# A change to a kernel

A Trainium2 kernel in Tile for eight cores. Each change is traced through the code before it is run; then its result is given, and at the end why.

## The inputs

From the reference program:

~~~python
kernel_name = 'mk_decoder_postln_d1_seqx_r8_79860c'
~~~

The reference program's inputs, by name, type and shape, before any split over the cores:

~~~text
x: bfloat16 [16, 56, 512]
ctx_4096: bfloat16 [16, 1500, 512]
L0_attn_norm_w: bfloat16 [512]
L0_attn_in_proj_w: bfloat16 [18560, 512]
L0_attn_conv_w: bfloat16 [10240, 4]
L0_attn_conv_b: bfloat16 [10240]
L0_attn_dt_bias: bfloat16 [128]
L0_attn_A_log: bfloat16 [128]
L0_attn_Dp: bfloat16 [128]
L0_attn_gnorm_w: bfloat16 [8192]
L0_attn_out_proj_w: bfloat16 [512, 8192]
L0_ffn_W_base: bfloat16 [512, 512]
L0_ffn_b_base: bfloat16 [512]
L0_ffn_W_router: bfloat16 [8, 512]
L0_ffn_lora_A: bfloat16 [8, 16, 512]
L0_ffn_lora_B: bfloat16 [8, 512, 16]
~~~

## The kernel

This version passes the check below.

~~~python
from concourse import bass, mybir
AF = mybir.ActivationFunctionType
OP = mybir.AluOpType
AX = mybir.AxisListType
ET = mybir.EngineType
bf = mybir.dt.bfloat16
f32 = mybir.dt.float32
GROUPS = [list(range(8))]
EPS = 1e-5
LNEXP = "natural_log_exp_and_others"
def input_shard_spec():
    return {}
def kernel(tc, ins, outs):
    nc = tc.nc
    V, A, G, T, SY = nc.vector, nc.scalar, nc.gpsimd, nc.tensor, nc.sync
    ins = {k: v[tuple(slice(None) for _ in v.shape)] for k, v in ins.items()}
    x = ins["x"]
    ctx = ins["ctx_4096"]
    W = ins["L0_attn_in_proj_w"]
    out = outs[0]
    with (
        tc.tile_pool(name="const", bufs=1) as cp,
        tc.tile_pool(name="work", bufs=2) as wp,
        tc.tile_pool(name="psum", bufs=8, space=bass.MemoryType.PSUM) as pp,
        tc.manual_schedule(engines={ET.PE, ET.Activation, ET.DVE, ET.Pool, ET.SP}),
    ):
        def ps(shape, dt=f32, name="ps"):
            return pp.tile(shape, dt, name=name, tag="ps")
        ones = cp.tile([128, 512], bf, name="ones")
        V.memset(ones[:], 1.0)
        ident = cp.tile([128, 128], bf, name="ident")
        G.memset(ident[:], 0.0)
        U = cp.tile([112, 112], bf, name="U")
        V.memset(U[:], 1.0)
        mCB = cp.tile([112, 112], bf, name="mCB")
        V.memset(mCB[:], 1.0)
        epsc = cp.tile([128, 1], f32, name="epsc")
        V.memset(epsc[:], EPS)
        nhalf = cp.tile([128, 1], f32, name="nhalf")
        V.memset(nhalf[:], -0.5)
        erow = cp.tile([1, 184], f32, name="erow")
        V.memset(erow[:, 0:128], 1.0)
        V.memset(erow[:, 128:184], EPS)
        onesd = cp.tile([128, 128], bf, name="onesd")
        V.memset(onesd[:], 1.0 / 512)
        nX = 6
        Xs = [cp.tile([128, 8, 60], bf, name=f"X{i}") for i in range(nX)]
        for t in Xs:
            V.memset(t[:, :, 0:4], 0.0)
        def warm(n):
            junk = ps([128, 512])
            for _ in range(n):
                T.matmul(junk[:], lhsT=ones[:, 0:128], rhs=ones[:], start=True, stop=True)
        warm(9)
        nw = cp.tile([128, 4], bf, name="nw")
        A.dma_start(out=nw[:], in_=ins["L0_attn_norm_w"].rearrange("(k p) -> p k", p=128))
        xT = [cp.tile([128, 4, 448], bf, name=f"xT{h}") for h in range(2)]
        xn = cp.tile([128, 4, 448], bf, name="xn")
        def load_xT(h):
            SY.dma_start_transpose(out=xT[h][:], in_=x[8 * h : 8 * h + 8].rearrange("b s d -> (b s) d"))
        load_xT(0)
        load_xT(1)
        A.preload_act_table_set(LNEXP)
        pida = nc.scalar.partition_id()
        wdn = cp.tile([16, 512], bf, name="wdn")
        A.dma_start(out=wdn[:], in_=W[bass.ds(pida * 16 + 18432, 16), :])
        Wdt = cp.tile([128, 4, 16], bf, name="Wdt")
        pid = nc.sync.partition_id()
        def loadT(name, row0, n):
            t = cp.tile([128, 4, n], bf, name=name)
            SY.dma_start_transpose(out=t[:], in_=W[bass.ds(row0, n), :])
            return t
        WB = loadT("WB", pid * 128 + 16384, 128)
        WC = loadT("WC", pid * 128 + 17408, 128)
        Wh = [loadT("Wh0", pid * 1024 + 8192, 256)]
        Wg = [loadT("Wg0", pid * 1024, 256)]
        for q in range(1, 4):
            Wh.append(loadT(f"Wh{q}", pid * 1024 + 8192 + 256 * q, 256))
            Wg.append(loadT(f"Wg{q}", pid * 1024 + 256 * q, 256))
        WoT = cp.tile([128, 8, 512], bf, name="WoT")
        SY.dma_start_transpose(out=WoT[:], in_=ins["L0_attn_out_proj_w"][:, bass.ds(pid * 1024, 1024)])
        KT = [cp.tile([128, 4, 1504], bf, name=f"KT{h}") for h in range(2)]
        KTt = [cp.tile([128, 4, 16], bf, name=f"KTt{h}") for h in range(2)]
        Mraw = cp.tile([128, 4 * 1792], bf, name="Mraw")
        M = [Mraw[0:112, q * 1792 : (q + 1) * 1792].rearrange("p (a i) -> p a i", a=16) for q in range(4)]
        VV0 = cp.tile([128, 2, 6, 512], bf, name="VV0")
        VV = [VV0[:], Mraw[:, 0:6144].rearrange("p (g c d) -> p g c d", g=2, c=6)]
        xo = cp.tile([128, 512], bf, name="xo")
        RA = cp.tile([128, 4, 144], bf, name="RA")
        WbT = cp.tile([128, 4, 512], bf, name="WbT")
        LB = cp.tile([128, 512], bf, name="LB")
        for h in range(2):
            src = ctx[bass.ds(pid + 8 * h, 1)].rearrange("o s d -> (o s) d")
            SY.dma_start_transpose(out=KT[h][:, :, 0:1488], in_=src[0:1488, :])
            SY.dma_start_transpose(out=KTt[h][:], in_=src[1484:1500, :])
        SY.dma_start_transpose(out=RA[:, :, 0:128], in_=ins["L0_ffn_lora_A"].rearrange("e r d -> (e r) d"))
        SY.dma_start_transpose(out=WbT[:], in_=ins["L0_ffn_W_base"][:, :])
        G.affine_select(out=ident[:], in_=ident[:], pattern=[[-1, 128]], compare_op=OP.not_equal, fill=1.0, base=0, channel_multiplier=1)
        G.affine_select(out=mCB[:], in_=mCB[:], pattern=[[1, 112]], compare_op=OP.is_ge, fill=0.0, base=0, channel_multiplier=-1)
        G.affine_select(out=mCB[:, 56:112], in_=mCB[:, 56:112], pattern=[[0, 56]], compare_op=OP.is_ge, fill=0.0, base=-56, channel_multiplier=1)
        G.affine_select(out=U[:], in_=U[:], pattern=[[-1, 112]], compare_op=OP.is_gt, fill=0.0, base=0, channel_multiplier=1)
        G.affine_select(out=U[:, 0:56], in_=U[:, 0:56], pattern=[[0, 56]], compare_op=OP.is_ge, fill=0.0, base=55, channel_multiplier=-1)
        pidg = nc.gpsimd.partition_id()
        cw = cp.tile([128, 10, 4], bf, name="cw")
        cb = cp.tile([128, 10], bf, name="cb")
        cwd, cbd = ins["L0_attn_conv_w"], ins["L0_attn_conv_b"]
        alog = cp.tile([112, 16], bf, name="alog")
        G.dma_start(out=alog[:], in_=ins["L0_attn_A_log"][bass.ds(pidg * 16, 16)].unsqueeze(0).to_broadcast([112, 16]))
        dtb = cp.tile([112, 16], bf, name="dtb")
        G.dma_start(out=dtb[:], in_=ins["L0_attn_dt_bias"][bass.ds(pidg * 16, 16)].unsqueeze(0).to_broadcast([112, 16]))
        for j, base in ((8, 8192), (9, 9216)):
            G.dma_start(out=cw[:, j, :], in_=cwd[bass.ds(pidg * 128 + base, 128), :])
        diag = [cp.tile([128, 4, 128], bf, name=f"diag{j}") for j in range(10)]
        def mk_diag(eng, j):
            eng.tensor_tensor(
                out=diag[j][:],
                in0=ident[:].unsqueeze(1).to_broadcast([128, 4, 128]),
                in1=cw[:, j, :].unsqueeze(2).to_broadcast([128, 4, 128]),
                op=OP.mult,
            )
        nwf = cp.tile([128, 4], f32, name="nwf")
        cwf = cp.tile([128, 10, 4], f32, name="cwf")
        cbf = cp.tile([128, 10], f32, name="cbf")
        gwf = cp.tile([128, 8], f32, name="gwf")
        dpf = cp.tile([128, 8], f32, name="dpf")
        triX = cp.tile([112, 56, 16], bf, name="triX")
        ident2 = cp.tile([128, 128], bf, name="ident2")
        Aneg = cp.tile([112, 16], f32, name="Aneg")
        SI = cp.tile([128, 64], bf, name="SI")
        SIf = cp.tile([128, 64], f32, name="SIf")
        SW = cp.tile([128, 128], f32, name="SW")
        bb = cp.tile([1, 512], bf, name="bb")
        dt = [cp.tile([112, 4, 16], f32, name=f"dt{h}") for h in range(2)]
        rsb = [cp.tile([128, 448], f32, name=f"rsb{h}") for h in range(2)]
        L = cp.tile([112, 4, 16, 56], bf, name="L")
        OC = ((0, 3), (3, 4))
        send = [cp.tile([128, 8, b - a, 56], bf, name=f"send{j}") for j, (a, b) in enumerate(OC)]
        recvs = [[cp.tile([128, 8, b - a, 56], bf, name=f"recv{h}{j}") for j, (a, b) in enumerate(OC)] for h in range(2)]
        hT = xT
        s2 = cp.tile([128, 4, 448], bf, name="s2")
        am1 = [t[0:112, 2 * i : 2 * i + 2, :].rearrange("p a b -> p (a b)").rearrange("p (i a) -> p i a", a=16) for t in (xn, s2) for i in range(2)]
        s2b = Mraw[:].rearrange("p (d t) -> p d t", d=4)[:, :, 896:1344]
        sqs = (s2[:], s2b)
        rp = {}
        def rms_mm(h):
            rp[h] = ps([128, 448])
            for d in range(4):
                T.matmul(rp[h][:], lhsT=ones[:, 0:128], rhs=sqs[h][:, d, :], start=d == 0, stop=d == 3)
        def rms_act(h):
            A.activation(out=rsb[h][:], in_=rp[h][:], func=AF.Ln, scale=1.0 / 512, bias=epsc[:])
            A.activation(out=rsb[h][:], in_=rsb[h][:], func=AF.Exp, scale=-0.5)
        def dt_mm(src):
            p = ps([112, 4, 16])
            for q in range(4):
                for d in range(4):
                    T.matmul(p[:, q, :], lhsT=src[:, d, q * 112 : q * 112 + 112], rhs=Wdt[:, d, :], start=d == 0, stop=d == 3)
            return p
        def dts_a(h, p, rst=None):
            z = wp.tile([112, 4, 16], f32, name="z")
            if rst is not None:
                V.tensor_tensor(out=z[:], in0=p[:], in1=rst[:].unsqueeze(2).to_broadcast([112, 4, 16]), op=OP.mult)
                V.tensor_tensor(out=z[:], in0=z[:], in1=dtb[:].unsqueeze(1).to_broadcast([112, 4, 16]), op=OP.add)
            else:
                V.tensor_tensor(out=z[:], in0=p[:], in1=dtb[:].unsqueeze(1).to_broadcast([112, 4, 16]), op=OP.add)
            az = wp.tile([112, 4, 16], f32, name="az")
            V.scalar_tensor_tensor(out=az[:], in0=z[:], scalar=-1.0, in1=z[:], op0=OP.mult, op1=OP.max)
            A.activation(out=az[:], in_=az[:], func=AF.Exp, scale=-1.0)
            A.activation(out=az[:], in_=az[:], func=AF.Ln, bias=1.0)
            return z, az
        def dts_b(h, z, az):
            V.scalar_tensor_tensor(out=dt[h][:], in0=z[:], scalar=0.0, in1=az[:], op0=OP.max, op1=OP.add)
            aa = wp.tile([112, 4, 16], bf, name="aa")
            V.tensor_tensor(out=aa[:], in0=dt[h][:], in1=Aneg[:].unsqueeze(1).to_broadcast([112, 4, 16]), op=OP.mult)
            return aa
        def seg(q, aa, eng, am=None):
            if am is None:
                am = Mraw[0:112, q * 1792 : q * 1792 + 896].rearrange("p (i a) -> p i a", a=16)
            eng.tensor_tensor(
                out=am,
                in0=aa[:, q, :].unsqueeze(1).to_broadcast([112, 56, 16]),
                in1=triX[:],
                op=OP.mult,
            )
            return am
        def seg_exp(q, am):
            for e in range(2):
                p = ps([112, 8, 56])
                T.matmul(p[:], lhsT=U[:], rhs=am.rearrange("p i a -> p a i")[:, e * 8 : e * 8 + 8, :], start=True, stop=True)
                A.activation(out=L[:, q, e * 8 : e * 8 + 8, :], in_=p[:], func=AF.Exp)
        st = {}
        xctr = [0]
        actr = [0]
        def wsel(kind):
            if kind == "B":
                return WB, 0, 8
            if kind == "C":
                return WC, 0, 9
            return Wh[kind // 2], (kind % 2) * 128, kind
        def proj(src, w, c0):
            p = ps([128, 448])
            for d in range(4):
                T.matmul(p[:], lhsT=w[:, d, c0 : c0 + 128], rhs=src[:, d, :], start=d == 0, stop=d == 3)
            return p
        def s_proj_mm(it, raw=False):
            h, kind = it
            w, c0, j = wsel(kind)
            st[it] = {"p": proj(xn if raw else hT[h], w, c0)}
        def s_proj_ev(it, raw=False):
            h, kind = it
            p = st[it].pop("p")
            X = Xs[xctr[0] % nX]
            xctr[0] += 1
            src = p[:].rearrange("p (b t) -> p b t", b=8)
            if raw:
                V.tensor_tensor(out=X[:, :, 4:60], in0=src, in1=rsb[0][:].rearrange("p (b t) -> p b t", b=8), op=OP.mult)
            else:
                A.copy(out=X[:, :, 4:60], in_=src)
            st[it]["X"] = X
            if it in DVE_CONV:
                t = (x1, z2)[actr[0] % 2][:, 0:448]
                actr[0] += 1
                acc = t.rearrange("p (b t) -> p b t", b=8)
                if it != (1, 0):
                    A.activation(out=acc, in_=X[:, :, 1:57], func=AF.Copy, scale=cwf[:, wsel(kind)[2], 0:1])
                st[it]["acc"] = acc, t
        def s_proj(it, raw=False):
            s_proj_mm(it, raw)
            s_proj_ev(it, raw)
        def s_conv(it):
            h, kind = it
            _, _, j = wsel(kind)
            X = st[it]["X"]
            if it in DVE_CONV:
                acc, accf = st[it].pop("acc")
                if it == (1, 0):
                    V.tensor_scalar(out=acc, in0=X[:, :, 1:57], scalar1=cwf[:, j, 0:1], scalar2=None, op0=OP.mult)
                for i in range(1, 4):
                    V.scalar_tensor_tensor(out=acc, in0=X[:, :, 1 + i : 57 + i], scalar=cwf[:, j, i : i + 1], in1=acc, op0=OP.mult, op1=OP.add)
                src = accf
            else:
                pc = ps([128, 448])
                for i in range(4):
                    T.matmul(pc[:].rearrange("p (b t) -> p b t", b=8), lhsT=diag[j][:, i, :], rhs=X[:, :, 1 + i : 57 + i], start=i == 0, stop=i == 3)
                src = pc[:]
            st[it]["pc"] = src
        def s_silu(it):
            h, kind = it
            j = wsel(kind)[2]
            hid = wp.tile([128, 448], bf, name="hid", bufs=7)
            A.activation(out=hid[:], in_=st[it].pop("pc"), func=AF.Silu, bias=cbf[:, j : j + 1])
            st[it]["hid"] = hid
        def s_gate(it):
            h, k = it
            pg = proj(hT[h], Wg[k // 2], (k % 2) * 128)
            sg = wp.tile([128, 448], bf, name="sg", bufs=6)
            A.activation(out=sg[:], in_=pg[:], func=AF.Silu)
            st[it]["sg"] = sg
        def s_tr(it):
            h, k = it
            hid = st[it]["hid"]
            pt = ps([112, 4, 128], bf)
            for q in range(4):
                T.transpose(pt[:, q, :], hid[:, q * 112 : q * 112 + 112], ident[:])
            hd = wp.tile([112, 4, 2, 64], bf, name="hd", bufs=5)
            V.tensor_tensor(
                out=hd[:],
                in0=pt[:].rearrange("p q (a b) -> p q a b", a=2),
                in1=dt[h][:, :, 2 * k : 2 * k + 2].unsqueeze(3).to_broadcast([112, 4, 2, 64]),
                op=OP.mult,
            )
            st[it]["hd"] = hd
        def s_Y(it, sq_eng=None, yy_eng=None, late=False):
            h, k = it
            s = st[it]
            py = ps([128, 448])
            for q in range(4):
                for e in range(2):
                    T.matmul(py[64 * e : 64 * e + 64, q * 112 : q * 112 + 112], lhsT=s["hd"][:, q, e, :], rhs=M[q][:, 2 * k + e, :], start=True, stop=True)
            y1 = wp.tile([128, 448], bf, name="y1", bufs=3)
            V.scalar_tensor_tensor(out=y1[:], in0=s["hid"][:], scalar=dpf[:, k : k + 1], in1=py[:], op0=OP.mult, op1=OP.add)
            yy = wp.tile([128, 448], bf, name="yy", bufs=11)
            (yy_eng or V).tensor_tensor(out=yy[:], in0=y1[:], in1=s["sg"][:], op=OP.mult)
            sq = wp.tile([128, 448], bf, name="sq", bufs=5)
            s["yy"], s["sq"] = yy, sq
            if not late:
                s_sq(it, sq_eng)
        def s_sq(it, sq_eng=None):
            h, k = it
            yy, sq = st[it]["yy"], st[it]["sq"]
            if sq_eng is None:
                A.activation(out=sq[:], in_=yy[:], func=AF.Square)
            else:
                sq_eng.tensor_tensor(out=sq[:], in0=yy[:], in1=yy[:], op=OP.mult)
            if k % 2 and k < 7:
                G.tensor_tensor(out=sq[:], in0=sq[:], in1=st[(h, k - 1)]["sq"][:], op=OP.add)
            if k == 3:
                G.tensor_tensor(out=sq[:], in0=sq[:], in1=st[(h, 1)]["sq"][:], op=OP.add)
        pss = {}
        def s_ss(it):
            h, k = it
            if k < 3 or k == 4:
                return
            if k == 3:
                pss[h] = ps([128, 448])
            T.matmul(pss[h][:], lhsT=ones[:, 0:128], rhs=st[it]["sq"][:], start=k == 3, stop=k == 7)
        def cbM(h):
            Bt, Ct = st[(h, "B")]["hid"], st[(h, "C")]["hid"]
            p = ps([112, 4, 112])
            cbm = wp.tile([112, 4, 112], bf, name="cbm", bufs=1)
            for q in range(4):
                T.matmul(p[:, q, :], lhsT=Bt[:, q * 112 : q * 112 + 112], rhs=Ct[:, q * 112 : q * 112 + 112], start=True, stop=True)
            V.tensor_tensor(out=cbm[:], in0=p[:], in1=mCB[:].unsqueeze(1).to_broadcast([112, 4, 112]), op=OP.mult)
            st[(h, "cbm")] = cbm
        def mkM(h, q, eng):
            cbm = st[(h, "cbm")]
            eng.tensor_tensor(
                out=M[q].rearrange("p a (b i) -> p a b i", b=2),
                in0=L[:, q].unsqueeze(2).to_broadcast([112, 16, 2, 56]),
                in1=cbm[:, q].rearrange("p (b i) -> p b i", b=2).unsqueeze(1).to_broadcast([112, 16, 2, 56]),
                op=OP.mult,
            )
        def gnorm(h):
            rs = rsb[h]
            A.activation(out=rs[:], in_=pss[h][:], func=AF.Ln, scale=1.0 / 1024, bias=epsc[:])
            A.activation(out=rs[:], in_=rs[:], func=AF.Exp, scale=-0.5)
            return rs
        def outp(h, po, oc, ks):
            for k in ks:
                T.matmul(po[:], lhsT=WoT[:, k, oc * 128 : oc * 128 + 128], rhs=st[(h, k)]["yy"][:], start=k == 0, stop=k == 7)
        def evac_out(h, po, oc, rs, eng):
            eng.tensor_tensor(
                out=send[oc // 3][:, :, oc % 3, :],
                in0=po[:].rearrange("p (s t) -> p s t", s=8),
                in1=rs[:].rearrange("p (s t) -> p s t", s=8),
                op=OP.mult,
            )
        def out_a2a(h, pos, rs, mid=None):
            flat = lambda t: t[:].rearrange("p r o t -> p r (o t)")
            with tc.collective(replica_groups=GROUPS, shared_outs=[flat(t) for t in recvs[h]], sems=2) as cc:
                for oc in range(4):
                    mid(oc) if mid else outp(h, pos[oc], oc, [7])
                    evac_out(h, pos[oc], oc, rs, V)
                    if oc > 1:
                        j = oc - 2
                        cc.remote_dma_broadcast_einops(flat(recvs[h][j]), flat(send[j]), remote_sem=cc.sems[j], rearrange="R P S F -> S P R F")
                for j in range(2):
                    cc.wait_inc(cc.sems[j], 16, acquire=[flat(recvs[h][j])])
        x2b = cp.tile([128, 512], bf, name="x2b")
        x1 = cp.tile([128, 512], f32, name="x1")
        z2 = cp.tile([128, 512], f32, name="z2")
        zt = [cp.tile([128, 4, 56 * (b - a)], f32, name=f"zt{j}") for j, (a, b) in enumerate(OC)]
        Pt = [cp.tile([128, 768], bf, name=f"P{h}") for h in range(2)]
        qTs = [cp.tile([128, 4, 64], bf, name=f"qT{h}") for h in range(2)]
        qlo = [cp.tile([128, 4, 64], bf, name=f"qlo{h}") for h in range(2)]
        jt = {}
        def norm(dst, src, mv, r, n, lo=0):
            V.tensor_scalar(out=dst, in0=src, scalar1=mv[lo : lo + n, 0:1], scalar2=r[lo : lo + n], op0=OP.subtract, op1=OP.mult)
        def at_sum(j):
            r = recvs[0][j][:].rearrange("p r o t -> p r (o t)")
            t = zt[j]
            G.tensor_tensor(out=t[:], in0=r[:, 0:4], in1=r[:, 4:8], op=OP.add)
            G.tensor_tensor(out=t[:, 0:2], in0=t[:, 0:2], in1=t[:, 2:4], op=OP.add)
            G.tensor_tensor(out=t[:, 0], in0=t[:, 0], in1=t[:, 1], op=OP.add)
        def at_ln_z(h, j):
            lo = 64 * h
            a, b = OC[j]
            if (h, "z") not in jt:
                zb = wp.tile([128, 4, 56], bf, name="zb", bufs=1)
                zs = wp.tile([128, 4, 56], bf, name="zs", bufs=1)
                jt[h, "z"] = [None, None], zb, zs
            zl, zb, zs = jt[h, "z"]
            z = ps([128, b - a, 56])
            r = recvs[h][j]
            def resid(start, stop):
                for d in range(a, b):
                    T.matmul(z[:, d - a, :], lhsT=xo[lo : lo + 56, d * 128 : d * 128 + 128], rhs=ident2[lo : lo + 56, lo : lo + 56], start=start, stop=stop, skip_group_check=True)
            if h == 0:
                resid(True, True)
                zf = zt[j][:, 0].rearrange("p (o t) -> p o t", o=b - a)
                V.tensor_tensor(out=zf, in0=zf, in1=z[:], op=OP.add)
            else:
                for R in range(8):
                    T.matmul(z[:], lhsT=ident[:], rhs=r[:, R], start=R == 0, stop=R == 7)
                    if R == 0:
                        resid(False, False)
                zf = z[:]
            V.tensor_copy(out=zb[:, a:b], in_=zf)
            V.tensor_tensor(out=zs[:, a:b], in0=zb[:, a:b], in1=zb[:, a:b], op=OP.mult)
            zl[j] = zf
        def at_ln_s(h, ds=range(4)):
            z, zb, zs = jt[h, "z"]
            if (h, "p") not in jt:
                jt[h, "p"] = p = [ps([128, 56]) for _ in range(2)]
                T.matmul(p[1][:], lhsT=erow[:, 0:128], rhs=erow[:, 128:184], start=True, stop=False)
            p = jt[h, "p"]
            for d in ds:
                T.matmul(p[0][:], lhsT=onesd[:], rhs=zb[:, d], start=d == 0, stop=d == 3)
                T.matmul(p[1][:], lhsT=onesd[:], rhs=zs[:, d], start=False, stop=d == 3)
        def at_ln_v(h):
            z, zb, zs = jt[h, "z"]
            p = jt[h, "p"]
            mean = wp.tile([128, 56], f32, name="mean")
            V.tensor_copy(out=mean[:], in_=p[0][:])
            m2 = wp.tile([128, 56], f32, name="m2")
            V.tensor_tensor(out=m2[:], in0=mean[:], in1=mean[:], op=OP.mult)
            V.tensor_tensor(out=m2[:], in0=p[1][:], in1=m2[:], op=OP.subtract)
            dd = wp.tile([128, 4, 56], f32, name="dd")
            for j, (a, b) in enumerate(OC):
                V.tensor_tensor(out=dd[:, a:b], in0=z[j], in1=mean[:].unsqueeze(1).to_broadcast([128, b - a, 56]), op=OP.subtract)
            jt[h, "ln"] = dd, m2
        def at_ln_b(h):
            dd, m2 = jt[h, "ln"]
            A.activation(out=m2[:], in_=m2[:], func=AF.Ln)
            A.activation(out=m2[:], in_=m2[:], func=AF.Exp, scale=-0.5)
            V.tensor_tensor(out=qTs[h][:, :, 0:56], in0=dd[:], in1=m2[:].unsqueeze(1).to_broadcast([128, 4, 56]), op=OP.mult)
        def at_x1(h):
            lo = 64 * h
            dd, m2 = jt[h, "ln"]
            G.tensor_tensor(out=dd[:], in0=dd[:], in1=m2[:].unsqueeze(1).to_broadcast([128, 4, 56]), op=OP.mult)
            G.tensor_tensor(out=qlo[h][:, :, 0:56], in0=dd[:], in1=qTs[h][:, :, 0:56], op=OP.subtract)
        def at_x1t(h):
            lo = 64 * h
            p = ps([128, 512])
            for d in range(4):
                for i, src in enumerate((qTs[h], qlo[h])):
                    T.matmul(p[lo : lo + 64, d * 128 : d * 128 + 128], lhsT=src[:, d, :], rhs=ident[:], start=i == 0, stop=i == 1)
            jt[h, "x1p"] = p
        def at_x1v(h):
            lo = 64 * h
            A.copy(out=x1[lo : lo + 64, :], in_=jt[h, "x1p"][lo : lo + 64, :])
        CH = ((0, 512), (512, 750))
        def at_score_mm(h):
            qT = qTs[h]
            S = [ps([128, b - a]) for a, b in CH]
            for c, (a, b) in enumerate(CH):
                for d in range(4):
                    for g in range(2):
                        T.matmul(S[c][64 * g : 64 * g + 64, :], lhsT=qT[:, d, :], rhs=KT[h][:, d, g * 750 + a : g * 750 + b], start=d == 0, stop=d == 3)
            jt[h, "S"] = S
        def at_softmax(h):
            S = jt[h, "S"]
            nmx = wp.tile([128, 2], f32, name="mx")
            for c in range(2):
                V.tensor_reduce(out=nmx[:, c : c + 1], in_=S[c][:], axis=AX.X, op=OP.max, negate=True)
            nm = wp.tile([128, 1], f32, name="nm")
            V.tensor_tensor(out=nm[:], in0=nmx[:, 0:1], in1=nmx[:, 1:2], op=OP.min)
            P = Pt[h]
            ss = wp.tile([128, 2], f32, name="ss")
            for c, (a, b) in enumerate(CH):
                A.activation(out=P[:, a:b], in_=S[c][:], func=AF.Exp, bias=nm[:], accum_out=ss[:, c : c + 1])
            jt[h] = (P, ss, nm)
        def at_f(h):
            P, ss, nm = jt[h]
            pm = ps([128, 1])
            T.matmul(pm[:], lhsT=SW[:], rhs=nm[:], start=True, stop=True)
            mm = wp.tile([128, 1], f32, name="mm")
            V.scalar_tensor_tensor(out=mm[:], in0=pm[:], scalar=nm[:], in1=nm[:], op0=OP.min, op1=OP.subtract)
            f = wp.tile([128, 1], f32, name="f")
            A.activation(out=f[:], in_=mm[:], func=AF.Exp)
            jt[h] = (P, ss, f)
        def at_pt(h):
            P, ss, f = jt[h]
            PTa = wp.tile([128, 4, 128], bf, name="PTa")
            PTb = wp.tile([128, 2, 128], bf, name="PTb")
            for a, b in ((0, 4), (4, 6)):
                pt = ps([128, b - a, 128], bf)
                for c in range(a, b):
                    T.transpose(pt[:, c - a, :], P[:, c * 128 : c * 128 + 128], ident[:])
                (V.tensor_copy if a == 0 and h == 1 else A.copy)(out=(PTa if a == 0 else PTb)[:], in_=pt[:])
            jt[h] = ([PTa[:, c] if c < 4 else PTb[:, c - 4] for c in range(6)], ss, f)
        def at_tot(h):
            PT, ss, f = jt[h]
            lo = 64 * h
            fs = wp.tile([128, 1], f32, name="fs")
            V.scalar_tensor_tensor(out=fs[:], in0=ss[:, 0:1], scalar=ss[:, 1:2], in1=f[:], op0=OP.add, op1=OP.mult)
            if "Z" not in jt:
                jt["Z"], jt["tot"] = [ps([128, 256]) for _ in range(2)], ps([128, 1])
            T.matmul(jt["tot"][lo : lo + 64, :], lhsT=SIf[:], rhs=fs[:], start=True, stop=True)
        def at_pv(h, j):
            PT, ss, f = jt[h]
            Oc = wp.tile([128, 256], bf, name=f"Oc{j}")
            O = ps([128, 256])
            for c in range(6):
                for g in range(2):
                    T.matmul(O[64 * g : 64 * g + 64, :], lhsT=PT[c][:, 64 * g : 64 * g + 64], rhs=VV[h][:, g, c, j * 256 : j * 256 + 256], start=c == 0, stop=c == 5)
            if j == 0:
                A.mul(out=Oc[:], in_=O[:], mul=f[:])
            else:
                if h == 1:
                    jt["rS"] = wp.tile([128, 1], f32, name="rS")
                    V.reciprocal(out=jt["rS"][:], in_=jt["tot"][:])
                V.tensor_scalar(out=Oc[:], in0=O[:], scalar1=f[:], scalar2=None, op0=OP.mult)
            jt[h, "Oc", j] = Oc
        def at_z(h, j):
            lo = 64 * h
            T.matmul(jt["Z"][j][lo : lo + 64, :], lhsT=SI[:], rhs=jt[h, "Oc", j][:], start=True, stop=True)
        def rstd(mv):
            r = wp.tile([128, 1], f32, name="brs")
            A.activation(out=r[:], in_=mv[:, 1:2], func=AF.Ln, bias=epsc[:])
            A.activation(out=r[:], in_=r[:], func=AF.Exp, scale=-0.5)
            return r
        def ffn():
            Z, tot = jt["Z"], jt["tot"]
            H2 = [slice(0, 256), slice(256, 512)]
            rS = jt["rS"]
            s6 = wp.tile([128, 2, 6], f32, name="bst")
            mv = wp.tile([128, 2], f32, name="bmv")
            for j in range(2):
                V.scalar_tensor_tensor(out=z2[:, H2[j]], in0=Z[j][:], scalar=rS[:], in1=x1[:, H2[j]], op0=OP.mult, op1=OP.add)
            for j in range(2):
                V.bn_stats(out=s6[:, j], in_=z2[:, H2[j]])
            V.bn_aggr(out=mv[:], in_=s6[:])
            rr = rstd(mv)
            xT2 = [wp.tile([128, 2, 128], bf, name=f"x2T{j}", bufs=1) for j in range(2)]
            for j in range(2):
                norm(x2b[:, H2[j]], z2[:, H2[j]], mv, rr, 128)
                p = ps([128, 2, 128], bf)
                for d in range(2):
                    T.transpose(p[:, d, :], x2b[:, (2 * j + d) * 128 : (2 * j + d) * 128 + 128], ident[:])
                (A.copy if j == 0 else V.tensor_copy)(out=xT2[j][:], in_=p[:])
            x2 = x1
            norm(x2[:], z2[:], mv, rr, 128)
            HR = ps([128, 8])
            for d in range(4):
                T.matmul(HR[:], lhsT=xT2[d // 2][:, d % 2, :], rhs=RA[:, d, 128:136], start=d == 0, stop=d == 3)
            HT = ps([128, 128])
            for d in range(4):
                T.matmul(HT[:], lhsT=RA[:, d, 0:128], rhs=xT2[d // 2][:, d % 2, :], start=d == 0, stop=d == 3)
            F = [ps([128, 256]) for _ in range(2)]
            def base(j):
                T.matmul(F[j][:], lhsT=ones[0:1, 0:128], rhs=bb[:, H2[j]], start=True, stop=False)
                for d in range(4):
                    T.matmul(F[j][:], lhsT=xT2[d // 2][:, d % 2, :], rhs=WbT[:, d, H2[j]], start=False, stop=d == 3)
            def res(j):
                V.tensor_tensor(out=x2[:, H2[j]], in0=F[j][:], in1=x2[:, H2[j]], op=OP.add)
            base(0)
            n1 = wp.tile([128, 1], f32, name="n1")
            V.tensor_reduce(out=n1[:], in_=HR[:], axis=AX.X, op=OP.max, negate=True)
            m8 = wp.tile([128, 8], f32, name="m8")
            V.max(out=m8[:], in_=HR[:])
            e = wp.tile([128, 8], f32, name="e")
            A.activation(out=e[:], in_=HR[:], func=AF.Exp, bias=n1[:])
            HTs = wp.tile([128, 128], f32, name="HTs")
            A.copy(out=HTs[:], in_=HT[:])
            we = wp.tile([128, 8, 16], bf, name="we")
            den = wp.tile([128, 1], f32, name="den")
            bc = lambda t: t.unsqueeze(2).to_broadcast([128, 8, 16])
            V.scalar_tensor_tensor(out=we[:], in0=bc(HR[:]), scalar=m8[:, 1:2], in1=bc(e[:]), op0=OP.is_ge, op1=OP.mult, accum_out=den[:])
            wT = ps([128, 128])
            T.matmul(wT[:], lhsT=we[:].rearrange("p e r -> p (e r)"), rhs=ident[:], start=True, stop=True)
            base(1)
            V.reciprocal(out=den[:], in_=den[:])
            res(0)
            hwT = wp.tile([128, 128], bf, name="hwT")
            V.tensor_tensor(out=hwT[:], in0=wT[:], in1=HTs[:], op=OP.mult)
            res(1)
            z3 = z2
            FL = [ps([128, 256]) for _ in range(2)]
            s6 = wp.tile([128, 2, 6], f32, name="bst")
            mv = wp.tile([128, 2], f32, name="bmv")
            for j in range(2):
                T.matmul(FL[j][:], lhsT=hwT[:], rhs=LB[:, H2[j]], start=True, stop=True)
            for j in range(2):
                V.scalar_tensor_tensor(out=z3[:, H2[j]], in0=FL[j][:], scalar=den[:], in1=x2[:, H2[j]], op0=OP.mult, op1=OP.add)
            for j in range(2):
                V.bn_stats(out=s6[:, j], in_=z3[:, H2[j]])
            V.bn_aggr(out=mv[:], in_=s6[:])
            rr = rstd(mv)
            fin = wp.tile([128, 2, 256], bf, name="fin", bufs=1)
            ev = VV0[:].rearrange("p g c d -> p (g c d)")
            every = [ev[:, j * 2048 : j * 2048 + 2048].rearrange("p (r c) -> p r c", r=8) for j in range(2)]
            rows = [slice(0, 56), slice(64, 120)]
            with tc.collective(replica_groups=GROUPS, shared_outs=every, sems=2) as cc:
                for j in range(2):
                    norm(fin[:, j], z3[:, H2[j]], mv, rr, 128)
                    for h in range(2):
                        cc.remote_dma_broadcast_einops(every[j][rows[h]], fin[rows[h], j], remote_sem=cc.sems[j], repeat="R p c -> S p R c")
                for j in range(2):
                    cc.wait_inc(cc.sems[j], 32, acquire=[every[j]])
            for j in range(2):
                for h in range(2):
                    (SY if h == 0 else A).dma_start(out=out[8 * h : 8 * h + 8, :, j * 256 : j * 256 + 256].rearrange("r s d -> s r d"), in_=every[j][64 * h : 64 * h + 56])
        def late_loads():
            for h in range(2):
                G.tensor_copy(out=KT[h][:, :, 1488:1500], in_=KTt[h][:, :, 4:16])
        def load_v(h, eng, p):
            G.memset(VV[h][96:128, :, 5, :], 0.0)
            srcg = ctx[bass.ds(p + 8 * h, 1)].rearrange("o s d -> (o s) d")
            for g in range(2):
                s = srcg[750 * g : 750 * g + 640, :]
                eng.dma_start(out=VV[h][:, g, 0:5, :], in_=s.rearrange("(c p) d -> p c d", p=128))
                eng.dma_start(out=VV[h][0:110, g, 5, :], in_=srcg[750 * g + 640 : 750 * g + 750, :])
        def load_xo(h):
            SY.dma_start(out=xo[64 * h : 64 * h + 56, :], in_=x[bass.ds(pid + 8 * h, 1)].rearrange("o s d -> (o s) d"))
        wr = cp.tile([8, 512], bf, name="wr")
        lbn = cp.tile([128, 4, 8, 16], bf, name="lbn")
        def load_ffn():
            SY.dma_start(out=wr[:], in_=ins["L0_ffn_W_router"][:, :])
            for oc in range(4):
                SY.dma_start(out=lbn[:, oc], in_=ins["L0_ffn_lora_B"][:, oc * 128 : oc * 128 + 128, :].rearrange("e p r -> p e r"))
            SY.dma_start(out=bb[:], in_=ins["L0_ffn_b_base"].unsqueeze(0))
        def ffn_weights():
            p = ps([128, 4, 8], bf)
            for d in range(4):
                T.transpose(p[:, d, :], wr[:, d * 128 : d * 128 + 128], ident[0:8, 0:8])
            V.tensor_copy(out=RA[:, :, 128:136], in_=p[:])
            p = ps([128, 512], bf)
            for oc in range(4):
                T.transpose(p[:, oc * 128 : oc * 128 + 128], lbn[:, oc].rearrange("p e r -> p (e r)"), ident[:])
            V.tensor_scalar(out=LB[:], in0=p[:], scalar1=32.0, scalar2=None, op0=OP.mult)
        DVE_CONV = {(0, 3), (0, 5), (1, "C"), (0, 6), (1, 0), (1, 2), (1, 3), (1, 4), (1, 5)}
        V.tensor_copy(out=nwf[:], in_=nw[:])
        xsc = lambda dst, h, d: V.tensor_scalar(out=dst[:, d, :], in0=xT[h][:, d, :], scalar1=nwf[:, d : d + 1], scalar2=None, op0=OP.mult)
        A.activation(out=s2[:, 0:2], in_=xT[0][:, 0:2], func=AF.Square)
        V.tensor_tensor(out=s2[:, 2:4], in0=xT[0][:, 2:4], in1=xT[0][:, 2:4], op=OP.mult)
        for d in range(4):
            xsc(xn, 0, d)
        def rs_tok(h):
            pr = ps([112, 4])
            for q in range(4):
                for d in range(4):
                    T.matmul(pr[:, q : q + 1], lhsT=sqs[h][:, d, q * 112 : q * 112 + 112], rhs=ones[:, 0:1], start=d == 0, stop=d == 3)
            rst = wp.tile([112, 4], f32, name="rst")
            A.activation(out=rst[:], in_=pr[:], func=AF.Ln, scale=1.0 / 512, bias=epsc[0:112])
            A.activation(out=rst[:], in_=rst[:], func=AF.Exp, scale=-0.5)
            return rst
        warm(1)
        rst = rs_tok(0)
        A.activation(out=s2b[:, 0:2], in_=xT[1][:, 0:2], func=AF.Square)
        pw = ps([128, 4, 16], bf)
        for d in range(4):
            T.transpose(pw[:, d, :], wdn[:, d * 128 : d * 128 + 128], ident[0:16, 0:16])
        V.tensor_tensor(out=Wdt[:], in0=pw[:], in1=nw[:].unsqueeze(2).to_broadcast([128, 4, 16]), op=OP.mult)
        V.tensor_tensor(out=s2b[:, 2:4], in0=xT[1][:, 2:4], in1=xT[1][:, 2:4], op=OP.mult)
        tri = wp.tile([112, 56], bf, name="tri", bufs=1)
        V.tensor_tensor(out=tri[:], in0=mCB[:, 0:56], in1=mCB[:, 56:112], op=OP.add)
        V.tensor_copy(out=triX[:], in_=tri[:].unsqueeze(2).to_broadcast([112, 56, 16]))
        warm(2)
        G.dma_start(out=cw[:, 0:8, :], in_=cwd[bass.ds(pidg * 1024, 1024), :].rearrange("(k p) f -> p k f", p=128))
        mk_diag(G, 8)
        mk_diag(G, 9)
        for j, base in ((8, 8192), (9, 9216)):
            G.dma_start(out=cb[:, j : j + 1], in_=cbd[bass.ds(pidg * 128 + base, 128)].unsqueeze(1))
        G.dma_start(out=cb[:, 0:8], in_=cbd[bass.ds(pidg * 1024, 1024)].rearrange("(k p) -> p k", p=128))
        dpt = cp.tile([128, 8], bf, name="dpt")
        dps = ins["L0_attn_Dp"][bass.ds(pidg * 16, 16)].rearrange("(k two) -> two k", two=2)
        for i in range(2):
            G.dma_start(out=dpt[64 * i : 64 * i + 64, :], in_=dps[i : i + 1, :].to_broadcast([64, 8]))
        gw = cp.tile([128, 8], bf, name="gw")
        G.dma_start(out=gw[:], in_=ins["L0_attn_gnorm_w"][bass.ds(pidg * 1024, 1024)].rearrange("(k p) -> p k", p=128))
        A.activation(out=Aneg[:], in_=alog[:], func=AF.Exp)
        pd0 = dt_mm(xT[0])
        rms_mm(0)
        rms_mm(0)
        z0 = dts_a(0, pd0, rst)
        rms_act(0)
        V.tensor_scalar(out=Aneg[:], in0=Aneg[:], scalar1=-1.0, scalar2=None, op0=OP.mult)
        rst = rs_tok(1)
        aa = dts_b(0, *z0)
        ams = [seg(q, aa, V) for q in range(4)]
        warm(2)
        seg_exp(0, ams[0])
        seg_exp(1, ams[1])
        seg_exp(2, ams[2])
        seg_exp(3, ams[3])
        pd1 = dt_mm(xT[1])
        hsc = lambda d: V.scalar_tensor_tensor(out=hT[0][:, d, :], in0=xT[0][:, d, :], scalar=nwf[:, d : d + 1], in1=rsb[0][:], op0=OP.mult, op1=OP.mult)
        for d in range(3):
            hsc(d)
        z1 = dts_a(1, pd1, rst)
        rms_mm(1)
        rms_act(1)
        A.preload_act_table_set("silu_and_others")
        hsc(3)
        s_proj_mm((0, "B"), True)
        s_proj_ev((0, "B"), True)
        s_proj_mm((0, "C"), True)
        s_conv((0, "B"))
        s_proj_mm((0, 0), True)
        V.tensor_copy(out=cbf[:], in_=cb[:])
        s_proj_ev((0, "C"), True)
        aa1 = dts_b(1, *z1)
        mk_diag(G, 0)
        s_conv((0, "C"))
        s_proj_ev((0, 0), True)
        for j in range(1, 8):
            mk_diag(G, j)
        for t in Pt:
            G.memset(t[:, 750:768], 0.0)
        for h in range(2):
            G.memset(qTs[h][:, :, 56:64], 0.0)
            G.memset(qlo[h][:, :, 56:64], 0.0)
        for q in range(4):
            seg(q, aa1, G, am1[q])
        load_v(0, SY, pid)
        load_xo(0)
        load_xo(1)
        load_ffn()
        V.tensor_tensor(out=SI[:], in0=ident[:, 0:64], in1=ident[:, 64:128], op=OP.add)
        V.tensor_tensor(out=ident2[:], in0=ident[:], in1=ident[:], op=OP.add)
        V.tensor_copy(out=SIf[:], in_=SI[:])
        V.tensor_copy(out=SW[:, 0:64], in_=ident[:, 64:128])
        V.tensor_copy(out=SW[:, 64:128], in_=ident[:, 0:64])
        s_silu((0, "B"))
        s_silu((0, "C"))
        V.tensor_copy(out=cwf[:], in_=cw[:])
        V.tensor_copy(out=dpf[:], in_=dpt[:])
        seq = [(0, k) for k in range(6)] + [(1, "B"), (1, "C"), (0, 6), (0, 7)] + [(1, k) for k in range(8)]
        n = len(seq)
        def wo_scale(k):
            V.tensor_scalar(out=WoT[:, k, :], in0=WoT[:, k, :], scalar1=gwf[:, k : k + 1], scalar2=None, op0=OP.mult)
        at = lambda i: seq[i] if 0 <= i < n else None
        isk = lambda i: 0 <= i < n and isinstance(seq[i][1], int)
        pos = {}
        i01 = seq.index((0, 7))
        i10 = seq.index((1, 0))
        for i in range(1, n + 1):
            if i == 2:
                for d in range(4):
                    V.scalar_tensor_tensor(out=hT[1][:, d, :], in0=xT[1][:, d, :], scalar=nwf[:, d : d + 1], in1=rsb[1][:], op0=OP.mult, op1=OP.mult)
            if i == 3:
                V.tensor_copy(out=gwf[:], in_=gw[:])
            if 3 <= i <= 6:
                wo_scale(i - 3)
            if i == i01 + 4:
                late_loads()
            if i == n - 3:
                ffn_weights()
            if i == i01 + 2:
                A.preload_act_table_set(LNEXP)
                s_proj_mm(seq[i])
                s_tr((0, 7))
                wo_scale(4)
                wo_scale(5)
                for q in range(2):
                    seg_exp(q, am1[q])
                s_Y((0, 6), G)
                wo_scale(6)
                s_Y((0, 7), V)
                wo_scale(7)
                for q in range(2, 4):
                    seg_exp(q, am1[q])
                for q in range(4):
                    mkM(1, q, V if q < 3 else G)
                s_ss((0, 3))
                s_ss((0, 5))
                s_proj_ev(seq[i])
                s_conv(seq[i - 1])
                for oc in range(4):
                    pos[oc] = ps([128, 448])
                    outp(0, pos[oc], oc, range(7))
                    if oc == 0:
                        s_ss((0, 6))
                        s_ss((0, 7))
                        rs0 = gnorm(0)
                s_silu(seq[i - 1])
                s_gate(seq[i - 1])
                out_a2a(0, pos, rs0)
                continue
            if at(i):
                s_proj(seq[i])
            if at(i - 2) == (1, "C"):
                s_silu((1, "C"))
            if i == 1:
                cbM(0)
                for q in range(4):
                    mkM(0, q, V)
            pcv = at(i - 1) and seq[i - 1] not in DVE_CONV
            if at(i - 1):
                s_conv(seq[i - 1])
            if pcv:
                s_silu(seq[i - 1])
            if isk(i - 1):
                s_gate(seq[i - 1])
            if at(i - 1) and not pcv and seq[i - 1] != (1, "C"):
                s_silu(seq[i - 1])
            if isk(i - 2) and i != i01 + 2:
                s_tr(seq[i - 2])
            y = i - 3
            if isk(y) and y != i01 and seq[y] != (0, 6):
                s_Y(seq[y], None, V if seq[y] in ((1, 4), (1, 5)) else G, True)
            if i == i01 + 1:
                cbM(1)
            if isk(i - 4) and seq[i - 4] not in ((0, 6), (0, 7)):
                s_sq(seq[i - 4])
            if i in (n - 5, n - 4):
                at_sum(i - n + 5)
            if i == n - 2:
                at_ln_z(0, 0)
                at_ln_z(0, 1)
            if i == n:
                at_ln_s(0)
        A.preload_act_table_set(LNEXP)
        s_tr((1, 7))
        s_sq((1, 5))
        s_Y((1, 6))
        pos = [ps([128, 448])]
        outp(1, pos[0], 0, range(6))
        s_Y((1, 7), V)
        at_ln_v(0)
        at_ln_b(0)
        load_v(1, SY, pid)
        pos.append(ps([128, 448]))
        outp(1, pos[1], 1, range(6))
        at_x1(0)
        for k in range(3, 8):
            s_ss((1, k))
        rs1 = gnorm(1)
        def mid(oc):
            if oc > 1:
                pos.append(ps([128, 448]))
            outp(1, pos[oc], oc, [6, 7] if oc < 2 else range(8))
            if oc == 3:
                at_score_mm(0)
        out_a2a(1, pos, rs1, mid)
        at_softmax(0)
        at_x1t(0)
        at_x1v(0)
        warm(1)
        at_ln_z(1, 0)
        at_f(0)
        at_pt(0)
        at_ln_z(1, 1)
        at_ln_s(1)
        at_ln_v(1)
        at_ln_b(1)
        at_pv(0, 0)
        warm(1)
        at_x1(1)
        at_score_mm(1)
        at_tot(0)
        at_z(0, 0)
        at_x1t(1)
        at_softmax(1)
        at_pv(0, 1)
        at_f(1)
        at_pt(1)
        at_x1v(1)
        at_pv(1, 0)
        at_tot(1)
        at_pv(1, 1)
        at_z(0, 1)
        at_z(1, 0)
        at_z(1, 1)
        warm(9)
        ffn()
~~~

## The check

Each version is built for the chip and then run in the instruction-level simulator with its race detector on. The run must end, and the outputs must be finite and agree with the reference within bounds. A version can fail by a data race, a semaphore race, a deadlock, NaN or inf, wrong values, a read of memory that it has not written, or a refusal by the build. The simulator fills memory that was never written with NaN and refuses most reads of bytes that still belong to an earlier tile. Tile gives a tile its slot at its first write; tiles of one tag take their slots in the order in which the code first writes them, while other ready work may be reordered; a deadlock over slots is found when the kernel is built.

## Change 1, to the kernel above

~~~diff
--- before.py
+++ after.py
@@ -385,7 +385,10 @@
                         resid(False, False)
                 zf = z[:]
             V.tensor_copy(out=zb[:, a:b], in_=zf)
-            V.tensor_tensor(out=zs[:, a:b], in0=zb[:, a:b], in1=zb[:, a:b], op=OP.mult)
+            if h == 1 and j == 1:
+                A.activation(out=zs[:, a:b], in_=zf, func=AF.Square)
+            else:
+                V.tensor_tensor(out=zs[:, a:b], in0=zb[:, a:b], in1=zb[:, a:b], op=OP.mult)
             zl[j] = zf
         def at_ln_s(h, ds=range(4)):
             z, zb, zs = jt[h, "z"]
@@ -399,10 +402,14 @@
         def at_ln_v(h):
             z, zb, zs = jt[h, "z"]
             p = jt[h, "p"]
-            mean = wp.tile([128, 56], f32, name="mean")
-            V.tensor_copy(out=mean[:], in_=p[0][:])
             m2 = wp.tile([128, 56], f32, name="m2")
-            V.tensor_tensor(out=m2[:], in0=mean[:], in1=mean[:], op=OP.mult)
+            if h == 0:
+                mean = wp.tile([128, 56], f32, name="mean")
+                V.tensor_copy(out=mean[:], in_=p[0][:])
+                V.tensor_tensor(out=m2[:], in0=mean[:], in1=mean[:], op=OP.mult)
+            else:
+                mean = p[0]
+                A.activation(out=m2[:], in_=p[0][:], func=AF.Square)
             V.tensor_tensor(out=m2[:], in0=p[1][:], in1=m2[:], op=OP.subtract)
             dd = wp.tile([128, 4, 56], f32, name="dd")
             for j, (a, b) in enumerate(OC):
@@ -816,13 +823,12 @@
         at_softmax(0)
         at_x1t(0)
         at_x1v(0)
-        warm(1)
         at_ln_z(1, 0)
-        at_f(0)
         at_pt(0)
         at_ln_z(1, 1)
         at_ln_s(1)
         at_ln_v(1)
+        at_f(0)
         at_ln_b(1)
         at_pv(0, 0)
         warm(1)
~~~

### Trace

1. The hunks in order.
 - `at_ln_z`: for h=1, j=1 the write of `zs[:, 3:4]` moves from VectorE (`zb*zb`) to `A.activation(... in_=zf, func=AF.Square)`. It reads the PSUM tile `z` of shape [128,1,56].
 - `at_ln_v`: for h=0 nothing changes but order. For h=1 there is no `mean` tile of tag "mean". `mean = p[0]`, a PSUM tile [128,56] of tag "ps", and `m2` is written by ScalarE as the square of `p[0]`.
 - Tail: one `warm(1)` goes (one "ps" tile), and `at_f(0)` (tile `pm`, tiles `mm` and `f`) moves from before `at_pt(0)` to after `at_ln_v(1)`.

2. Hunk 1, shapes and writers. For h=1 the code sets `zf = z[:]`, and `OC[1] = (3, 4)`, so `zf` is [128,1,56] and `zs[:, 3:4]` is [128,1,56]. The matmuls over R=0..7 and `resid(False, False)` write all of `z` before the square in code order. ScalarE may read PSUM and write SBUF. The square now uses the fp32 value and not the bf16-rounded `zb`. That changes the second moment by a rounding only. `zs[:, 0:3]` still comes from VectorE at j=0, so all four `zs[:, d]` are written before `at_ln_s(1)`.

3. Do VectorE's `tensor_copy(out=zb[:, a:b], in_=zf)` and ScalarE's read of the same `zf` collide in one bank? The Trainium skill, on its PSUM page, counts read against read by two engines in one bank and quadrant as a collision. Tile's bank-level dependencies serialise a same-bank pair of two engines within one tensor, so the two reads are ordered. Closed.

4. Function tables. `A.preload_act_table_set(LNEXP)` was made before this stretch. Square already ran after the first LNEXP preload on `s2`, and the skill says that the compiler's back end puts a load before every activation needing one. A missing entry would cost time and not a value. Closed.

5. Hunk 2, the h=0 branch. `mean` is an SBUF tile and `z` is `[zt[0].., zt[1]..]`, also SBUF. The allocation of `m2` before `mean` is of no weight, since the tags differ. Same arithmetic as before.

6. Hunk 2, the h=1 branch, first instructions. `p[0]` is complete after d=3 of `at_ln_s(1)`. ScalarE writes `m2` = mean². Then `V.tensor_tensor(out=m2[:], in0=p[1][:], in1=m2[:], op=OP.subtract)` has one PSUM input and one SBUF input. It waits for ScalarE by the dependency on `m2`. Legal.

7. Hunk 2, the loop over `OC` for h=1. The line is `V.tensor_tensor(out=dd[:, a:b], in0=z[j], in1=mean[:].unsqueeze(1).to_broadcast(...), op=OP.subtract)`.
 - j=0: `z[0]` is `zf = z[:]` from `ps([128, 3, 56])`, in PSUM. `mean` is `p[0]` from `ps([128, 56])`, in PSUM.
 - j=1: `z[1]` is `ps([128, 1, 56])`, PSUM; `mean` again PSUM.
 Are two PSUM tensor inputs allowed to one VectorE instruction? `mean` is a broadcast tensor operand here and not a pointer scalar, so the skill's exemption for pointer scalars does not apply. The skill's PSUM page states that a VectorE instruction may take at most one tensor input from PSUM; given two, the second is read as zeros without an error. This operand pair breaks that rule on both trips.

8. Did the earlier version avoid this? There `mean` was copied to SBUF by `V.tensor_copy(out=mean[:], in_=p[0][:])`, so the subtraction had `z[j]` from PSUM and `mean` from SBUF. Other VectorE lines with PSUM also pair it with SBUF: `py` with `hid`, `HR` with `e`, `wT` with `HTs`, `F[j]` with `x2`. The new line is the only pair of two PSUM tensors.

9. Consequence if it were built and run as on the chip: `dd` = z − 0, so the row mean is not removed while `m2` still has mean² subtracted. `qTs[1]` and then `x1` for half 1 would carry an offset of mean/std. That is finite. If the build checks the operand rule, the kernel does not reach the simulator.

10. Hunk 3, the tuple in `jt[0]`. `at_softmax(0)` leaves `(P, ss, nm)`. `at_pt(0)` now comes first: it unpacks `nm` as its third item and stores `(PT, ss, nm)`. `at_f(0)` then unpacks `PT` as `P` (unused), reads `nm`, and stores `(PT, ss, f)`. `at_pv(0, 0)` and `at_tot(0)` find `PT`, `ss` and `f`. Names agree.
 The tags "nm" and "mx" have two buffers, and `at_softmax(1)` comes later than `at_f(0)`. Closed.

11. Slots of tag "ps", eight of them. First writes from `at_x1t(0)` on: x1p, z10, pta, ptb, z11, p0, p1, pm, O00, junk, then S of h=1. If each takes the slot of the tile eight before, O00 follows x1p, released by `at_x1v(0)`. The junk follows z10, last read by the `dd` loop. That loop needs only p0, p1, z10 and z11, all written on TensorE before junk, and ScalarE's square of p0. S[0] follows pta, already copied out by ScalarE.
 ScalarE's order is pt copies, Square of z11, Square of p0, then Exp for `f`, which needs `mm` on VectorE behind `dd`, which needs nothing later on ScalarE. No cycle.

12. Removed `warm(1)`: its junk tile is read by nobody and no wait goes with it. The `mean` tag has one user fewer, which frees nothing needed elsewhere. SBUF does not grow.

13. Weighing. Hunks 1 and 3 hold by steps 2 to 4 and 10 to 12. The fault is certain on every schedule: step 7's subtraction for h=1 with `z[j]` and `p[0]` both in PSUM. It is an operand combination that the hardware rule does not allow, so a refusal by the build would be met first; should the build accept it, wrong half-1 queries and residuals are the second possibility. The remaining chance is that neither the build nor the simulator enforces the rule. The forecast is a refusal.

Verdict before the run: the build refuses it (chance of passing: 22 in 100).

### Result

The version was refused by the build.

~~~text
AssertionError: tensor_tensor: in0 and in1 cannot both be in PSUM; an instruction reads at most one non-scalar input from PSUM (copy one to SBUF first)
~~~

## Trying a fix

Step 7 found this fault. In the message, in0 is `z[j]` and in1 is the broadcast of `mean`, which for h=1 is `p[0]`; both are PSUM tiles in the `dd` subtraction. The repair can supply the mean in SBUF, while the ScalarE square of `p[0]` can stay.

~~~diff
--- before.py
+++ after.py
@@ -404,10 +404,9 @@
             p = jt[h, "p"]
             m2 = wp.tile([128, 56], f32, name="m2")
+            mean = wp.tile([128, 56], f32, name="mean")
+            V.tensor_copy(out=mean[:], in_=p[0][:])
             if h == 0:
-                mean = wp.tile([128, 56], f32, name="mean")
-                V.tensor_copy(out=mean[:], in_=p[0][:])
                 V.tensor_tensor(out=m2[:], in0=mean[:], in1=mean[:], op=OP.mult)
             else:
-                mean = p[0]
                 A.activation(out=m2[:], in_=p[0][:], func=AF.Square)
             V.tensor_tensor(out=m2[:], in0=p[1][:], in1=m2[:], op=OP.subtract)
~~~

Both `dd` subtractions now pair a PSUM `z[j]` with an SBUF `mean`, and the `m2` subtraction has only `p[1]` in PSUM. The tile `mean` was there for both halves before the change, so SBUF does not grow. The copy and the square only read `p[0]`, in a fixed order. What remains is a fault hidden by the refusal, in the slots of tag "ps" or in the moved `at_f(0)`; the traced order shows no cycle. Chance of passing: 88 in 100.

The patched version passed the check.

The run confirms that one PSUM input per `dd` subtraction satisfies the build, and no hidden fault shows. The patched version was not run on a chip. The patch cures the fault and gives up only the direct use of `p[0]` as the mean. No printed line shows another place to mend.

## Why change 1 failed

A VectorE instruction may take at most one tensor input from PSUM. The Trainium skill's PSUM page gives this limit, and the build enforces it.

Before the change, `V.tensor_copy(out=mean[:], in_=p[0][:])` into a `wp` tile protected the subtraction for h=1. For h=0 `z[j]` is a slice of `zt` in SBUF, so that call was never exposed.

On a chip. The build refuses this version, so no program exists and nothing reaches a chip.

The trace in hindsight. The forecast was right. Step 7 decided it, and step 8's claim of "the only pair of two PSUM tensors" holds on a recount.

Step 11 is false in one detail: it lists the first writes as "z11, p0, p1". `at_ln_s` first runs `T.matmul(p[1][:], lhsT=erow[:, 0:128], ...)`, so the order is z11, p1, p0. The slots named for O00, junk and S[0] do not move.

The result settles the doubt in step 13 over whether the build enforces the rule. The patched version passed with the ScalarE squares, the moved `at_f(0)` and the missing `warm(1)` together. That agrees with steps 2 to 4, 10 and 12 and with step 11's finding of no cycle, though no run tested one of these hunks alone.

To carry over. When a change drops a copy from PSUM to SBUF and lets VectorE read the PSUM tile directly, check the memory of the other tensor input at every later use and on every branch: here `z[j]` was SBUF for h=0 but PSUM for h=1.
